# A change to a kernel

A Trainium2 kernel in raw Bass. Each change is traced through the code before it is run; then its result is given, and at the end why.

## The inputs

From the reference program:

~~~python
kernel_name = 'mk_macaron_d1_jaxref_r8_15e8fd'
_drawn_inputs = setup_inputs
def setup_inputs(seed: int=0):
    np.random.seed(seed)
    _w = jnp.asarray
    def _L0_attn_setup():
        import jax, jax.numpy as jnp
        import numpy as np
        D_MODEL = 128
        N_HEADS = 16
        WINDOW = 32
        SEQ = 512
        BATCH = 1
        NEG_INF = -1e+30
        key = jax.random.key(seed)
        ks = jax.random.split(key, 5)
        scale = 0.02
        inp = {'x': jax.random.normal(ks[0], (BATCH, SEQ, D_MODEL), jnp.float32)}
        for i, name in enumerate(['Wq', 'Wk', 'Wv', 'Wo']):
            inp[name] = jax.random.normal(ks[1 + i], (D_MODEL, D_MODEL), jnp.float32) * scale
        for name in ['bq', 'bk', 'bv', 'bo']:
            inp[name] = jnp.zeros((D_MODEL,), jnp.float32)
        return inp
    _L0_attn_in = _L0_attn_setup()
    def _L0_ffn_setup():
        import jax, jax.numpy as jnp
        import numpy as np
        D_MODEL = 128
        D_FF = 512
        NUM_EXPERTS = 8
        key = jax.random.key(seed)
        ks = jax.random.split(key, 8)
        scale_in = 1.0 / np.sqrt(D_MODEL)
        scale_ff = 1.0 / np.sqrt(D_FF)
        x = jax.random.normal(ks[0], (4, 256, D_MODEL), dtype=jnp.float32)
        gate_w = jax.random.uniform(ks[1], (NUM_EXPERTS, D_MODEL), jnp.float32, -scale_in, scale_in)
        gate_b = jax.random.uniform(ks[2], (NUM_EXPERTS,), jnp.float32, -scale_in, scale_in)
        expert_bias = jnp.zeros((NUM_EXPERTS,), dtype=jnp.float32)
        w1 = jax.random.uniform(ks[3], (NUM_EXPERTS, D_MODEL, D_FF), jnp.float32, -scale_in, scale_in)
        b1 = jax.random.uniform(ks[4], (NUM_EXPERTS, D_FF), jnp.float32, -scale_in, scale_in)
        w2 = jax.random.uniform(ks[5], (NUM_EXPERTS, D_FF, D_MODEL), jnp.float32, -scale_ff, scale_ff)
        b2 = jax.random.uniform(ks[6], (NUM_EXPERTS, D_MODEL), jnp.float32, -scale_ff, scale_ff)
        return {'x': x, 'gate_w': gate_w, 'gate_b': gate_b, 'expert_bias': expert_bias, 'w1': w1, 'b1': b1, 'w2': w2, 'b2': b2}
    _L0_ffn_in = _L0_ffn_setup()
    _d = {'L0_attn_x': _L0_attn_in['x'], 'L0_attn_Wq': _L0_attn_in['Wq'], 'L0_attn_bq': _L0_attn_in['bq'], 'L0_attn_Wk': _L0_attn_in['Wk'], 'L0_attn_bk': _L0_attn_in['bk'], 'L0_attn_Wv': _L0_attn_in['Wv'], 'L0_attn_bv': _L0_attn_in['bv'], 'L0_attn_Wo': _L0_attn_in['Wo'], 'L0_attn_bo': _L0_attn_in['bo'], 'L0_ffn_gate_w': _L0_ffn_in['gate_w'], 'L0_ffn_gate_b': _L0_ffn_in['gate_b'], 'L0_ffn_expert_bias': _L0_ffn_in['expert_bias'], 'L0_ffn_w1': _L0_ffn_in['w1'], 'L0_ffn_b1': _L0_ffn_in['b1'], 'L0_ffn_w2': _L0_ffn_in['w2'], 'L0_ffn_b2': _L0_ffn_in['b2']}
    _x0 = _d['L0_attn_x']
    _d['L0_attn_x'] = jax.random.normal(jax.random.fold_in(jax.random.key(seed), 1), (16, 256, 128), dtype=_x0.dtype)
    del _x0
    return _d
def setup_inputs(seed=0):
    import zlib
    import numpy as np
    out = dict(_drawn_inputs(seed))
    spreads = {'L0_attn_bq': (0.0, 0.8),
     'L0_attn_bk': (0.0, 0.8),
     'L0_attn_bv': (0.0, 0.301),
     'L0_attn_bo': (0.0, 0.1),
     'L0_ffn_expert_bias': (0.0, 0.1)}
    factors = {'L0_attn_Wq': 8.0, 'L0_attn_Wk': 8.0, 'L0_attn_Wv': 3.79}
    for name, (base, spread) in spreads.items():
        noise = np.random.default_rng([zlib.crc32(name.encode()), seed]).standard_normal(out[name].shape)
        drawn = base * np.exp(spread * noise) if base else spread * noise
        out[name] = jnp.asarray(drawn.astype(out[name].dtype))
    for name, factor in factors.items():
        out[name] = (out[name] * factor).astype(out[name].dtype)
    return out
~~~

## The kernel

This version passes the check below. Parts that the changes do not touch are left out, as marked.

~~~python
from contextlib import ExitStack
import numpy as np
import concourse.bass as bass
from concourse import mybir
F32 = mybir.dt.float32
BF16 = mybir.dt.bfloat16
I32 = mybir.dt.int32
ALU = mybir.AluOpType
ACT = mybir.ActivationFunctionType
AX = mybir.AxisListType
P = 128
BATCH, SEQ, D = 16, 256, 128
HEADS, HD, WINDOW = 16, 8, 32
EXPERTS, DFF = 8, 512
# ... lines 15 to 17 left out
TILES = TOKENS // P
HALF_TILES = TILES // 2
HALF_TOKENS = TOKENS // 2
GROUP = 4
GATES0 = TILES // GROUP
def gates(I):
    return (I + 1) * GATES0 // 2 if I < 2 else GATES0 + (I - 1) * BATCH // 2
FTILES = (HALF_TOKENS + EXPERTS * (P - 1)) // P
FLOOPS, FREST = divmod(FTILES, 4)
assert FREST == 3
EBITS = 3
EDIGITS = 24 // EBITS
EWORDS = -(-FTILES // EDIGITS)
FC = DFF // P
QB = 32
# ... lines 33 to 45 stand in the diff
def constants():
    c = np.zeros((P, N_CONSTS), np.float32)
    def put(name, a):
        at, n = CONSTS[name]
        c[:, at:at + n] = np.broadcast_to(a, (P, n))
    p = np.arange(P)
    q, k = (p % QB)[:, None], np.arange(2 * QB)[None, :]
    allowed = np.where(k < QB, k > q, k - QB <= q)
    block = np.where(allowed, 0.0, NEG)
    no_previous = np.where(allowed & (k >= QB), 0.0, NEG)
    put("ident", np.eye(P))
# ... lines 57 to 63 stand in the diff
    put("tile_steps", (P * np.arange(HALF_TILES))[None, :])
    put("earlier_expert", (e[None, :] < e[:, None]).reshape(1, -1))
    put("tile_number", np.arange(EWORDS * EDIGITS)[None, :])
    put("digit", (float(EXPERTS) ** np.arange(EDIGITS))[None, :])
# ... lines 68 to 72 left out
def wait(eng, sem, value):
    if isinstance(value, int) and value <= 0:
        return
    eng.wait_ge(sem, value)
# ... lines 77 to 90 left out
        top = self.words[1:]
# ... lines 92 to 105 left out
        self.eng, self.sem, self.base, self.k = eng, sem, 0, 0
    def then(self, ins):
        self.k += 1
        ins.then_inc(self.sem, 1)
        self.eng.wait_ge(self.sem, self.base + self.k)
# ... lines 111 to 115 left out
def macaron(nc, x, Wq, bq, Wk, bk, Wv, bv, Wo, bo, gate_w, gate_b, expert_bias, w1, b1, w2, b2, consts, ids, out):
    with ExitStack() as ctx:
        def sb(name, shape, dt=F32):
            return ctx.enter_context(nc.sbuf_tensor(name, shape, dt))
        def sem(name):
            return ctx.enter_context(nc.semaphore(name))
        X = sb("X", [P, TILES, D])
        XN = sb("XN", [P, TILES, D])
# ... lines 124 to 128 left out
        WQ, WK, WV, WO = (sb(n, [P, D]) for n in ("WQ", "WK", "WV", "WO"))
        BQKV = sb("BQKV", [P, 3])
# ... lines 131 to 133 left out
        C = sb("C", [P, N_CONSTS])
        def const(name):
# ... lines 136 to 144 stand in the diff
        GN = sb("GN", [P, 2, GROUP, D])
        GT = sb("GT", [P, 2, GROUP * D])
        L = sb("L", [P, TILES, EXPERTS])
        L0 = sb("L0", [P, GROUP, EXPERTS])
# ... lines 149 to 176 left out
        ys = sb("ys", [P, 4, D])
        IDS = sb("IDS", [P, (HALF_TILES + FTILES) * ID_RUN], I32)
        token_of = sb("token_of", [P, FTILES, ID_RUN], I32)
# ... lines 180 to 198 stand in the diff
        ids_d = nc.dram_tensor("sorted_ids", [FTILES * P, ID_RUN], I32, kind="Internal").ap()
        y_d = nc.dram_tensor("y_by_token", [HALF_TOKENS + FTILES * P, D], F32, kind="Internal").ap()
        x_loaded = [sem(f"x_loaded{g}") for g in range(4)]
        w_gate = sem("w_gate_loaded")
        w_attention = sem("w_attention_loaded")
# ... lines 204 to 208 left out
        const_ready = sem("const_ready")
        bufs_zeroed = sem("bufs_zeroed")
        dve_step = sem("dve_step")
        norm_waits = sem("norm_waits")
# ... lines 213 to 216 left out
        x_mid = sem("x_after_ffn")
# ... lines 218 to 220 left out
        gn_ready = sem("gn_ready")
        gx_full = sem("gx_full")
        gt_ready = sem("gt_ready")
        gl_full = sem("gl_full")
        gl_done = sem("gl_done")
# ... lines 226 to 248 left out
        an_ready = sem("an_ready")
        at_full = sem("at_full")
        at_ready = sem("at_ready")
        qk_full = sem("qk_full")
        qk_ready = sem("qk_ready")
# ... lines 254 to 263 stand in the diff
        o_read = sem("o_read")
        N_GATE, N_ATTENTION = 5, 7
# ... lines 266 to 273 left out
        def store_out(eng, q):
            eng.wait_ge(dve_phase, 5 + q)
            o_t = out.rearrange("b s d -> (b s) d").rearrange("(t p) d -> p t d", p=P)
            eng.dma_start(o_t[:, 4 * q:4 * q + 4, :], X[:, 4 * q:4 * q + 4, :]).then_inc(out_stored, 16)
        @block.sync
        def _(sp):
# ... lines 280 to 303 left out
            def store(I, j, s):
                if I == 3:
                    return
                sp.wait_ge(y_ready, done(I * FTILES + j))
                sp.dma_start(ys_d[I % 2][bass.ds(j * P, P), :], ys[:, s, :]).then_inc(y_stored[s], 16)
            def begin_ffn(I):
                if I == 2:
                    for q in range(4):
                        sp.wait_ge(gathered[0][q], 64)
                if I == 3:
                    for s in range(4):
                        sp.wait_ge(y_scattered[s], ID_SCATTERS)
                    sp.dma_start(token_of[:], ids_d.rearrange("(j p) w -> p j w", p=P)).then_inc(token_of_loaded, 16)
                sp.wait_ge(scattered[I], 16 * HALF_TILES)
# ... lines 318 to 323 stand in the diff
                    for s in range(4):
                        load(I, i * 4 + 4 + s, s)
                        store(I, i * 4 + s, s)
                for j in range(FTILES - FREST - 4, FTILES):
                    if j + 4 < FTILES:
                        load(I, j + 4, j % 4)
                    if j == FTILES - 2 and I in (0, 2):
# ... lines 331 to 336 stand in the diff
            for s in range(4):
                sp.wait_ge(y_scattered[s], ID_SCATTERS + transfers(1, s, 4, 0))
            for q in range(4):
                rows = slice(q * 4 * P, (q + 1) * 4 * P)
                sp.dma_start(YG[:, HALF_TILES + 4 * q:HALF_TILES + 4 * q + 4, :],
                             y_d[rows, :].rearrange("(t p) d -> p t d", p=P)).then_inc(y_back[q], 16)
            sp.wait_ge(out_stored, 16 * 8)
        @block.gpsimd
# ... lines 345 to 360 stand in the diff
                        out=xs_d[I % 2], out_offset=bass.IndirectOffsetOnAxis(ap=slot[I][:, t:t + 1], axis=0),
                        in_=XN[:, (I % 2) * HALF_TILES + t, :], in_offset=None).then_inc(scattered[I], 16)
# ... lines 363 to 370 left out
            def rsqrt(first, n, norm):
                tiles = slice(first, first + n)
                pool.wait_ge(mv_ready, norm + 1)
                chain.then(pool.tensor_tensor(var_eps[:, tiles], mv[:, tiles, 1], eps[:, tiles], ALU.add))
                return pool.tensor_tensor(rstd[:, tiles], var_eps[:, tiles], minus_half[:, tiles], ALU.pow)
            def normalised(dst, b, k):
                pool.sem_inc(pool_waits, 1)
                chain.then(pool.tensor_tensor(dst, x_of(b), mv[:, k:k + 2, 0:1].broadcast_to([P, 2, D]), ALU.subtract))
                return pool.tensor_tensor(dst, dst, rstd[:, k:k + 2].unsqueeze(2).broadcast_to([P, 2, D]), ALU.mult)
            def x_of(b):
# ... lines 381 to 400 stand in the diff
                                       ALU.add).then_inc(bo_added, 1)
            for h in range(2):
# ... lines 403 to 410 stand in the diff
                        for q in range(4):
                            pool.wait_ge(gathered[I][q], 64)
                if b == FIRST_STEP:
# ... lines 414 to 436 left out
        def _(act):
# ... lines 438 to 444 left out
            def gate_turned(G, s, tile, n, bank):
                act.wait_ge(gn_ready, G + 1)
                nc.scalar.copy(XN[:, bass.ds(tile, n), :], GN[:, s, 0:n, :])
                act.wait_ge(gx_full, G + 1)
                act.wait_ge(gl_full, AHEAD + G - 1)
                nc.scalar.copy(GT[:, s, 0:n * D], PS[:, bank, 0:n * D]).then_inc(gt_ready, 1)
            def ffn(I):
# ... lines 452 to 488 left out
                relu(j + 2, 0, e.next(2))
                act.sem_inc(act_phase, 1)
# ... lines 491 to 539 stand in the diff
                gate_turned(G, G % 2, G * GROUP, GROUP, GATE_X_B[G % 2])
            act.wait_ge(w_ffn, 64)
            nc.scalar.mul(B2[:], B2[:], 0.5).then_inc(b2_halved, 1)
            act.sem_inc(act_phase, 1)
# ... lines 544 to 549 stand in the diff
            ffn(3)
# ... lines 551 to 553 left out
        def _(dve):
            chain = Chain(dve, dve_step)
            e = Experts(dve, "dve")
            for c in (w1_ready, hb_ready, y_ready, gl_done):
                dve.sem_inc(c, AHEAD)
            for s in range(4):
                dve.sem_inc(y_stored[s], 16)
            def prepare_constants():
                def repeated(name, n):
                    return const(name).unsqueeze(1).broadcast_to([P, n, 2 * QB])
# ... lines 564 to 574 stand in the diff
                dve.sem_inc(norm_waits, 1)
                for t in range(k, k + n):
                    last = nc.vector.bn_aggr(mv[:, t, :], stats[:, t, :])
                return last
            def tile_statistics(tile, k):
                return nc.vector.bn_stats(stats[:, k, :], X[:, bass.ds(tile, 1), :].rearrange("p o d -> p (o d)"))
            def half_statistics(h):
                for t in range(HALF_TILES):
                    tile = h * HALF_TILES + t
                    if tile % (TILES // 4) == 0:
                        dve.wait_ge(x_loaded[tile // (TILES // 4)], 16)
                        dve.sem_inc(norm_waits, 1)
                    last = nc.vector.bn_stats(stats[:, tile, :], X[:, tile, :])
                chain.then(last)
                statistics(h * HALF_TILES, HALF_TILES).then_inc(mv_ready, 1)
            def gate_norm(G):
                dve.wait_ge(gt_ready, AHEAD + G - 1)
                for t in range(GROUP):
                    tile = G * GROUP + t
# ... lines 594 to 603 stand in the diff
                                        ALU.add).then_inc(gl_done, 1)
            def route(I, meanwhile=lambda: None):
                shape = [P, HALF_TILES, EXPERTS]
                logits = L[:, (I % 2) * HALF_TILES:(I % 2 + 1) * HALF_TILES, :]
                dve.wait_ge(gl_done, AHEAD + gates(I))
# ... lines 609 to 635 left out
                    r_ge[:], const("tile_number").unsqueeze(2).broadcast_to([P, EWORDS * EDIGITS, EXPERTS]),
# ... lines 637 to 688 left out
                add_b2(j + 2, 2, FLOOPS, e.next(2))
# ... lines 690 to 753 stand in the diff
            def ffn_ahead(I):
                def ahead():
                    dve.sem_inc(dve_phase, 1)
                    begin_ffn(I)
                return ahead
            for h in range(2):
                dve.wait_ge(rstd_ready, h + 1)
                first, end = h * GATES0 // 2, (h + 1) * GATES0 // 2
                gate_norm(first)
                gate_norm(first + 1)
                for G in range(first, end):
                    if G + 2 < end:
                        gate_norm(G + 2)
                    dve.wait_ge(gl_done, AHEAD + G)
# ... lines 768 to 786 left out
            def first_half():
                for q in range(4):
                    dve.wait_ge(gathered[2][q], 64)
                    add_ffn(4 * q, 4).then_inc(dve_phase, 1)
            ffn(3, first_half)
            for q in range(4):
                dve.wait_ge(y_back[q], 16)
                add_ffn(HALF_TILES + 4 * q, 4).then_inc(dve_phase, 1)
        @block.tensor
        def _(pe):
            for c in (xt_full, ha_full, hb_full, y_full, gl_full):
# ... lines 798 to 812 stand in the diff
                pe.wait_ge(oh_ready, I + 1)
                pe.wait_ge(gl_done, AHEAD + gates(I))
# ... lines 815 to 818 left out
                for k in range(HALF_TILES):
                    last = mm(PS[:, BANK_DVE, P:P + EXPERTS], ones_b[:], oh[:, k * EXPERTS:(k + 1) * EXPERTS],
                              start=False, stop=(k == HALF_TILES - 1))
                last.then_inc(rank_full, 1)
            def ffn(I):
# ... lines 824 to 836 left out
                def down(j, s):
# ... lines 838 to 841 left out
                    for c in range(FC):
                        last = mm(PS[:, Y_B[s], 0:D], hT[:, s, c, :], w2s[:, s, c, :],
# ... lines 844 to 860 left out
                down(j + 2, 0)
# ... lines 862 to 952 stand in the diff
                first, end = h * GATES0 // 2, (h + 1) * GATES0 // 2
                for G in range(first, end + 1):
                    if G < end:
                        pe.wait_ge(gt_ready, AHEAD + G - 1)
                        gate_turn(G, G % 2, GROUP, GATE_X_B[G % 2])
                    if G > first:
                        pe.wait_ge(gl_done, AHEAD + G - 2)
# ... lines 960 to 969 left out
            def after_loop():
# ... lines 971 to 976 stand in the diff
            pe.wait_ge(act_phase, 4)
# ... lines 978 to 985 stand in the diff
def attention_schedule(eng, step, chain=None, steps=0, before=lambda b: None, after_loop=lambda: None,
                       after=lambda b: None, first=FIRST_STEP):
# ... lines 988 to 995 left out
    with eng.Fori(0, count) as i:
        if chain:
            chain.enter(i, 2 * steps)
        for s in range(2):
            step(i * 2 + (LOOP[0] + s), s, lambda k: True)
        if chain:
            chain.leave(count)
# ... lines 1003 to 1009 stand in the diff
        "L0_ffn_b1", "L0_ffn_w2", "L0_ffn_b2"]
# ... lines 1011 to 1028 left out
~~~

## The check

Each version is built for the chip and then run in the instruction-level simulator with its race detector on. The run must end, and the outputs must be finite and agree with the reference within bounds. A version can fail by a data race, a semaphore race, a deadlock, NaN or inf, wrong values, a read of memory that it has not written, or a refusal by the build. The simulator fills memory that was never written with NaN and refuses most reads of bytes that still belong to an earlier tile.

## Change 1, to the kernel above

~~~diff
--- before.py
+++ after.py
@@ -33,13 +33,15 @@
 NQB = SEQ // QB
 G4 = HEADS // 4
 KPAD = QB + SEQ
+VW = QB + 4
 SCALE = float(HD) ** -0.5
 AHEAD = 4
 CONSTS = {}
 _at = 0
-for _name, _n in (("ident", P), ("mask", 2 * QB), ("mask_first", 2 * QB), ("head_col", 4), ("head_row_bd", P),
+for _name, _n in (("ident", P), ("mask", 2 * QB), ("mask_first", 2 * QB), ("head_col", 4),
                   ("before", P), ("rank_down", EXPERTS), ("tile_steps", HALF_TILES),
-                  ("earlier_expert", EXPERTS * EXPERTS), ("tile_number", EWORDS * EDIGITS), ("digit", EDIGITS)):
+                  ("earlier_expert", EXPERTS * EXPERTS), ("tile_number", EWORDS * EDIGITS), ("digit", EDIGITS),
+                  ("repeated", P), ("previous", QB), ("quarter_col", 4)):
     CONSTS[_name] = (_at, _n)
     _at += _n
 N_CONSTS = _at
@@ -57,7 +59,9 @@
     put("mask", block)
     put("mask_first", no_previous)
     put("head_col", (p[:, None] // HD) % 4 == np.arange(4)[None, :])
-    put("head_row_bd", (p[None, :] // HD) % 4 == p[:, None] // QB)
+    put("repeated", p[None, :] % QB == (p % QB)[:, None])
+    put("previous", (p % QB)[:, None] > np.arange(QB)[None, :])
+    put("quarter_col", (p // QB)[:, None] == np.arange(4)[None, :])
     put("before", p[:, None] < p[None, :])
     e = np.arange(EXPERTS)
     put("rank_down", (EXPERTS - e)[None, :])
@@ -136,9 +140,8 @@
             at, n = CONSTS[name]
             return C[:, at:at + n]
         ident = const("ident")
-        ident_b = sb("ident_b", [P, P], BF16)
-        mask_b = sb("mask_b", [P, 512], BF16)
-        mask_first_b = sb("mask_first_b", [P, 512], BF16)
+        repeated_b = sb("repeated_b", [P, P], BF16)
+        mask_b = sb("mask_b", [P, NQB * 2 * QB], BF16)
         before_b = sb("before_b", [P, P], BF16)
         ones_b = sb("ones_b", [P, P], BF16)
         BQM = sb("BQM", [P, 4])
@@ -180,19 +183,22 @@
         zeros = sb("zeros", [P, D])
         AN = sb("AN", [P, 2, 2, D])
         AT = sb("AT", [P, 2, SEQ])
-        QH = sb("QH", [P, 2, 4, SEQ])
-        KG = sb("KG", [P, 2, G4, KPAD])
-        VB = sb("VB", [P, 2, NQB, P])
-        top = sb("top", [P, 2, 16])
-        E = sb("E", [P, 2, 16 * 2 * QB])
-        PT = sb("PT", [P, 2, (NQB + 1) * 256])
-        rden = sb("rden", [P, SEQ])
-        ON = sb("ON", [P, SEQ])
+        QH = sb("QH", [P, 2, NQB, 4 * QB])
+        KS = sb("KS", [P, 2, KPAD])
+        WVX = sb("WVX", [P, 4, 3, QB])
+        VB = sb("VB", [P, 2, NQB * 2 * G4, VW])
+        top = sb("top", [P, G4 * NQB])
+        E = sb("E", [P, 2, G4 * NQB, QB])
+        PT = sb("PT", [P, 2, G4 * NQB, QB])
+        PU = sb("PU", [P, 2, G4 * NQB, QB])
+        rden = sb("rden", [P, 2 * G4, 4])
+        ON = sb("ON", [P, 2, D])
         OT = sb("OT", [P, SEQ])
         PS = ctx.enter_context(nc.psum_tensor("PS", [P, 8, 512], F32))
         BANK_ACT, BANK_DVE = 6, 7
         GATE_X_B, GATE_L_B = (BANK_ACT, 0), (BANK_DVE, 1)
-        ND = (4, 5)
+        TURN_B, QK_B, V_B, O_B = 4, 5, 6, 7
+        LOGITS_AT = 2 * G4 * VW
         XT_B, HA_B, HB_B, Y_B = (0, 1), (2, 3), (4, 5), (6, 7)
         xs_d = [nc.dram_tensor(f"sorted_x{h}", [FTILES * P, D], F32, kind="Internal").ap() for h in range(2)]
         ys_d = [nc.dram_tensor(f"sorted_y{h}", [FTILES * P, D], F32, kind="Internal").ap() for h in range(2)]
@@ -254,10 +260,16 @@
         v_full = sem("v_full")
         v_ready = sem("v_ready")
         s_full = sem("scores_full")
+        s_half = sem("scores_of_previous_copied")
+        s_read = sem("scores_packed")
         s_ready = sem("scores_ready")
         e_ready = sem("exp_ready")
         pt_ready = sem("probs_turned")
+        pu_ready = sem("probs_of_previous")
         pv_full = sem("pv_full")
+        ot_full = sem("ot_full")
+        xn_copied = [sem(f"xn_copied{s}") for s in range(2)]
+        weights_turned = sem("value_weights_ready")
         on_ready = sem("normalised_ready")
         ot_ready = sem("ot_ready")
         o_full = sem("o_full")
@@ -318,6 +330,11 @@
                 sp.wait_ge(xt_full, done(I * FTILES - 1))
                 for s in range(4):
                     load(I, s, s)
+            def keep_normed():
+                with sp.Fori(0, BATCH // 2) as i:
+                    for s in range(2):
+                        sp.wait_ge(gn_ready, i * 2 + (GATES0 + s + 1))
+                        sp.dma_start(XN[:, bass.ds(i * 4 + 2 * s, 2), :], GN[:, s, 0:2]).then_inc(xn_copied[s], 16)
             begin_ffn(0)
             for I in range(4):
                 with sp.Fori(0, FLOOPS - 1) as i:
@@ -331,6 +348,7 @@
                         begin_ffn(I + 1)
                     store(I, j, j % 4)
                 if I == 1:
+                    keep_normed()
                     begin_ffn(2)
             for q in range(4):
                 store_out(sp, q)
@@ -345,16 +363,22 @@
         def _(pool):
             pool.memset(zeros[:], 0.0).then_inc(zeros_ready, 1)
             chain = Chain(pool, pool_step)
+            for s in range(2):
+                pool.sem_inc(xn_copied[s], 16)
             pool.memset(ones_b[:], 1.0)
             pool.memset(eps[:], EPS)
             chain.then(pool.memset(minus_half[:], -0.5))
             pool.memset(VB[:], 0.0)
-            pool.memset(KG[:], 0.0).then_inc(bufs_zeroed, 1)
+            pool.memset(KS[:], 0.0).then_inc(bufs_zeroed, 1)
             def spread(k, n):
                 return range(HALF_TILES * k // n, HALF_TILES * (k + 1) // n)
             def scatter(I, tiles):
                 pool.wait_ge(slots_ready, I + 1)
-                pool.wait_ge(gt_ready, AHEAD + gates(I))
+                if I < 2:
+                    pool.wait_ge(gt_ready, AHEAD + gates(I))
+                else:
+                    for s in range(2):
+                        pool.wait_ge(xn_copied[s], 16 + 64 * (I - 1))
                 pool.wait_ge(pads_zeroed[I % 2], 16)
                 for t in tiles:
                     pool.indirect_dma_start(
@@ -381,20 +405,27 @@
                 return X[:, bass.ds(b * 2, 2), :]
             def add_ffn(b):
                 pool.tensor_tensor(x_of(b), x_of(b), YG[:, bass.ds(b * 2, 2), :], ALU.add).then_inc(x_mid, 1)
+            def mask_previous(b, s):
+                pool.wait_ge(pt_ready, b + 1)
+                wait(pool, pv_full, b - 1)
+                pool.tensor_tensor(PU[:, s], PT[:, s], const("previous").unsqueeze(1).broadcast_to([P, G4 * NQB, QB]),
+                                   ALU.mult).then_inc(pu_ready, 1)
             def step(b, s, have):
-                if have(3) and not (isinstance(b, int) and b < 0):
-                    add_ffn(b + 3)
-                if not have(3) and not have(-1):
+                if have(-1):
+                    mask_previous(b - 1, 1 - s)
+                if have(4) and not (isinstance(b, int) and b < 0):
+                    add_ffn(b + 4)
+                if not have(3) and not have(-3):
                     return
-                chain.then(rsqrt(4 * s, 4, b + (2 - FIRST_STEP)))
-                if have(-1):
-                    pool.wait_ge(gt_ready, AHEAD + GATES0 + b - 2)
+                o = 1 - s
+                chain.then(rsqrt(4 * o, 4, b + (1 - FIRST_STEP)))
+                if have(-3):
+                    wait(pool, gx_full, GATES0 + b - 4 if have(-5) else 0)
+                    wait(pool, xn_copied[o], b * 8 - (8 + 8 * o) if have(-5) else 0)
+                    normalised(GN[:, o, 0:2], b - 3, 4 * o + 2).then_inc(gn_ready, 1)
                 if have(3):
                     wait(pool, at_full, b + 2)
-                if have(-1):
-                    normalised(GN[:, 1 - s, 0:2], b - 1, 4 * s + 2).then_inc(gn_ready, 1)
-                if have(3):
-                    normalised(AN[:, 1 - s], b + 3, 4 * s).then_inc(an_ready, 1)
+                    normalised(AN[:, o], b + 3, 4 * o).then_inc(an_ready, 1)
                     pool.wait_ge(an_ready, b + 4)
                     pool.sem_inc(pool_waits, 1)
                     pool.tensor_tensor(x_of(b + 3), x_of(b + 3), BO[:].unsqueeze(1).broadcast_to([P, 2, D]),
@@ -403,8 +434,16 @@
                 rsqrt(h * HALF_TILES, HALF_TILES, h).then_inc(rstd_ready, 1)
             for I in range(2):
                 scatter(I, range(HALF_TILES))
+            pool.wait_ge(w_attention, 16 * N_ATTENTION)
+            pool.wait_ge(const_ready, 1)
+            wv = WV[:].rearrange("p (g r j) -> p r g j", r=4, j=HD)
+            for t, sign in enumerate((-1.0, 1.0, 1.0)):
+                for r in range(4):
+                    pool.tensor_scalar(WVX[:, r, t, :].rearrange("p (g j) -> p g j", j=HD), wv[:, r], sign, None, ALU.mult)
+            chain.then(pool.tensor_copy(VB[:, :, :, QB:VW].rearrange("p s m h -> p (s m) h"),
+                                        const("quarter_col").unsqueeze(1).broadcast_to([P, 2 * NQB * 2 * G4, 4])))
+            pool.sem_inc(weights_turned, 1)
             gather(0, range(HALF_TILES))
-            pool.wait_ge(w_attention, 16 * N_ATTENTION)
             def before(b):
                 for first, I in ((FIRST_STEP, 0), (LOOP[0], 1)):
                     if b == first:
@@ -491,49 +530,58 @@
             def at_copy(b, s):
                 act.wait_ge(at_full, b + 1)
                 wait(act, v_full, b - 1)
-                nc.scalar.copy(AT[:, s, :], PS[:, BANK_ACT, 0:SEQ]).then_inc(at_ready, 1)
+                nc.scalar.copy(AT[:, s, :], PS[:, TURN_B, 0:SEQ]).then_inc(at_ready, 1)
             def qk_copy(b, s):
                 act.wait_ge(qk_full, b + 1)
-                wait(act, s_full, 2 * b - 2)
+                wait(act, s_full, b - 1)
                 for h in range(4):
-                    nc.scalar.activation(QH[:, s, h, :], PS[:, BANK_ACT, 0:SEQ], ACT.Identity,
+                    nc.scalar.activation(QH[:, s, :, h * QB:(h + 1) * QB],
+                                         PS[:, QK_B, 0:SEQ].rearrange("p (k q) -> p k q", q=QB), ACT.Identity,
                                          bias=BQM[:, h:h + 1], scale=const("head_col")[:, h:h + 1])
-                for g in range(G4):
-                    r = slice(32 * g, 32 * g + 32)
-                    last = nc.scalar.activation(KG[r, s, g, QB:KPAD], PS[r, BANK_ACT, SEQ:2 * SEQ], ACT.Identity,
-                                                bias=BQKV[r, 1:2])
-                last.then_inc(qk_ready, 1)
-            def exp(b, u):
-                act.wait_ge(s_ready, 2 * b + u + 1)
-                nc.scalar.activation(E[:, u, :], E[:, u, :], ACT.Exp, scale=SCALE).then_inc(e_ready, 1)
+                nc.scalar.activation(KS[:, s, QB:KPAD], PS[:, QK_B, SEQ:2 * SEQ], ACT.Identity,
+                                     bias=BQKV[:, 1:2]).then_inc(qk_ready, 1)
+            def copy_previous(b, s):
+                act.wait_ge(s_full, b + 1)
+                wait(act, pt_ready, b - 1)
+                nc.scalar.copy(E[:, s], PS[:, 0:G4, :].rearrange("p g (m w k) -> p (g m) w k", w=2, k=QB)[:, :, 0, :]
+                               ).then_inc(s_half, 1)
+            def exp(b, s):
+                act.wait_ge(s_ready, b + 1)
+                e2 = E[:, s].rearrange("p m k -> p (m k)")
+                nc.scalar.activation(e2, e2, ACT.Exp, scale=SCALE).then_inc(e_ready, 1)
+            def gate_copy(b, s, beside):
+                act.wait_ge(gx_full, GATES0 + b + 1)
+                if beside:
+                    act.wait_ge(ot_full, b + 3)
+                act.wait_ge(gl_full, AHEAD + GATES0 + b - 1)
+                nc.scalar.copy(GT[:, s, 0:2 * D], PS[:, TURN_B, SEQ:2 * SEQ]).then_inc(gt_ready, 1)
             def ot_bias(b):
-                act.wait_ge(on_ready, b + 1)
+                act.wait_ge(ot_full, b + 1)
                 wait(act, o_full, b)
-                nc.scalar.activation(OT[:], ON[:], ACT.Identity, bias=BQKV[:, 2:3]).then_inc(ot_ready, 1)
+                nc.scalar.activation(OT[:], PS[:, TURN_B, 0:SEQ], ACT.Identity, bias=BQKV[:, 2:3]).then_inc(ot_ready, 1)
             def values(b, s):
                 act.wait_ge(v_full, b + 1)
                 wait(act, pv_full, b - 1)
                 for r in range(4):
                     rows = slice(32 * r, 32 * r + 32)
-                    last = nc.scalar.copy(
-                        VB[rows, s].rearrange("p k (g r j) -> p (k g) r j", r=4, j=HD)[:, :, r, :],
-                        PS[rows, BANK_ACT, 2 * D:].rearrange("p (m j) -> p m j", j=HD))
+                    last = nc.scalar.copy(VB[rows, s, :, r * HD:(r + 1) * HD],
+                                          PS[rows, V_B, :].rearrange("p (m j) -> p m j", j=HD))
                 last.then_inc(v_ready, 1)
             def step(b, s, have):
                 if have(0):
-                    exp(b, 0)
-                if have(-2):
-                    gate_turned(GATES0 + b - 2, s, (b - 2) * 2, 2, BANK_ACT)
-                if have(1):
-                    values(b + 1, 1 - s)
-                if have(0):
-                    exp(b, 1)
+                    values(b, s)
                 if have(2):
                     at_copy(b + 2, s)
+                if have(1):
+                    copy_previous(b + 1, 1 - s)
+                if have(0):
+                    exp(b, s)
+                if have(2):
+                    qk_copy(b + 2, s)
+                if have(-3):
+                    gate_copy(b - 3, 1 - s, have(-1))
                 if have(-1):
                     ot_bias(b - 1)
-                if have(2):
-                    qk_copy(b + 2, s)
             act.wait_ge(const_ready, 1)
             act.wait_ge(bufs_zeroed, 1)
             for G in range(GATES0):
@@ -544,6 +592,7 @@
             ffn(0)
             ffn(1)
             act.wait_ge(w_attention, 16 * N_ATTENTION)
+            act.wait_ge(weights_turned, 1)
             attention_schedule(act, step)
             act.sem_inc(act_phase, 1)
             ffn(2)
@@ -564,11 +613,10 @@
                 def blocks(mask, at, n):
                     return mask[:, at * 2 * QB:(at + n) * 2 * QB].rearrange("p (m k) -> p m k", k=2 * QB)
                 dve.wait_ge(w_gate, 16 * N_GATE)
-                nc.vector.tensor_copy(ident_b[:], ident)
+                nc.vector.tensor_copy(repeated_b[:], const("repeated"))
                 nc.vector.tensor_copy(before_b[:], const("before"))
-                nc.vector.tensor_copy(blocks(mask_b, 0, 8), repeated("mask", 8))
-                nc.vector.tensor_copy(blocks(mask_first_b, 0, 4), repeated("mask_first", 4))
-                nc.vector.tensor_copy(blocks(mask_first_b, 4, 4), repeated("mask", 4))
+                nc.vector.tensor_copy(blocks(mask_b, 0, 1), repeated("mask_first", 1))
+                nc.vector.tensor_copy(blocks(mask_b, 1, NQB - 1), repeated("mask", NQB - 1))
                 nc.vector.tensor_scalar(BQM[:], const("head_col"), BQKV[:, 0:1], None,
                                         ALU.mult).then_inc(const_ready, 1)
             def statistics(k, n):
@@ -594,10 +642,10 @@
                     last = nc.vector.tensor_scalar(GN[:, G % 2, t, :], X[:, tile, :], mv[:, tile, 0:1],
                                                    rstd[:, tile:tile + 1], ALU.subtract, ALU.mult)
                 last.then_inc(gn_ready, 1)
-            def gate_logits(G, tile, n, bank):
+            def gate_logits(G, tile, n, bank, at=2 * D):
                 dve.wait_ge(gl_full, AHEAD + G + 1)
                 chain.then(nc.vector.tensor_tensor(
-                    L0[:, 0:n], PS[:, bank, 2 * D:2 * D + n * EXPERTS].rearrange("p (t e) -> p t e", t=n),
+                    L0[:, 0:n], PS[:, bank, at:at + n * EXPERTS].rearrange("p (t e) -> p t e", t=n),
                     GB[:, 0, :].unsqueeze(1).broadcast_to([P, n, EXPERTS]), ALU.add))
                 nc.vector.tensor_tensor(L[:, bass.ds(tile, n), :], L0[:, 0:n],
                                         GB[:, 1, :].unsqueeze(1).broadcast_to([P, n, EXPERTS]),
@@ -690,64 +738,67 @@
             def add_ffn(tile, n):
                 xt = X[:, tile:tile + n, :]
                 return nc.vector.tensor_tensor(xt, xt, YG[:, tile:tile + n, :], ALU.add)
-            def softmax(b, u):
-                sc = PS[:, 2 * u:2 * u + 2, :].rearrange("p k (m n) -> p (k m) n", n=2 * QB)
-                dve.wait_ge(s_full, 2 * b + u + 1)
-                chain.then(nc.vector.tensor_reduce(top[:, u, :], sc, AX.X, ALU.max))
-                nc.vector.tensor_tensor(E[:, u, :].rearrange("p (m n) -> p m n", n=2 * QB), sc,
-                                        top[:, u, :].unsqueeze(2).broadcast_to([P, 16, 2 * QB]),
+            def pack(b, s):
+                sc = PS[:, 0:G4, :].rearrange("p g (m w k) -> p (g m) w k", w=2, k=QB)
+                dve.wait_ge(s_half, b + 1)
+                nc.vector.tensor_tensor(E[:, s], E[:, s], sc[:, :, 1, :], ALU.max).then_inc(s_read, 1)
+            def subtract_max(b, s):
+                dve.wait_ge(s_read, b + 1)
+                dve.sem_inc(norm_waits, 1)
+                chain.then(nc.vector.tensor_reduce(top[:], E[:, s], AX.X, ALU.max))
+                nc.vector.tensor_tensor(E[:, s], E[:, s], top[:].unsqueeze(2).broadcast_to([P, G4 * NQB, QB]),
                                         ALU.subtract).then_inc(s_ready, 1)
-            def turn(b, s, u):
-                dve.wait_ge(e_ready, 2 * b + u + 1)
+            def turn(b, s):
+                dve.wait_ge(e_ready, b + 1)
                 wait(dve, pv_full, b - 1)
-                at = 4 * u * 256 + QB
-                dst = PT[:, s, :]
-                dst = bass.AP(dst.tensor, dst.offset + at, [dst.ap[0], [2 * QB, 16], [256 - QB, 2], [1, QB]])
-                nc.vector.transpose(dst, E[:, u, :].rearrange("p (m k n) -> p m k n", k=2, n=QB)).then_inc(pt_ready, 1)
-            def normalise(b, s):
+                nc.vector.transpose(PT[:, s], E[:, s]).then_inc(pt_ready, 1)
+            def normalise(b):
+                sums = PS[:, O_B, 0:2 * G4 * VW].rearrange("p (m w) -> p m w", w=VW)
                 dve.wait_ge(pv_full, b + 1)
-                chain.then(nc.vector.reciprocal(rden[:], PS[:, ND[s], SEQ:2 * SEQ]))
-                wait(dve, ot_ready, b)
-                nc.vector.tensor_tensor(ON[:], PS[:, ND[s], 0:SEQ], rden[:], ALU.mult).then_inc(on_ready, 1)
+                chain.then(nc.vector.reciprocal(rden[:], sums[:, :, QB:VW]))
+                wait(dve, ot_full, b)
+                nc.vector.tensor_tensor(ON[:].rearrange("p u (g h j) -> p (u g) h j", g=G4, j=HD),
+                                        sums[:, :, 0:QB].rearrange("p m (h j) -> p m h j", j=HD),
+                                        rden[:].unsqueeze(3).broadcast_to([P, 2 * G4, 4, HD]),
+                                        ALU.mult).then_inc(on_ready, 1)
             def residual(b):
                 dve.wait_ge(o_full, b + 1)
                 dve.wait_ge(bo_added, b + 1)
                 xt = X[:, bass.ds(b * 2, 2), :]
-                nc.vector.tensor_tensor(xt, xt, PS[:, BANK_DVE, 0:2 * D].rearrange("p (t n) -> p t n", t=2),
+                nc.vector.tensor_tensor(xt, xt, PS[:, O_B, 0:2 * D].rearrange("p (t n) -> p t n", t=2),
                                         ALU.add).then_inc(o_read, 1)
             def step(b, s, have):
                 if have(0):
-                    softmax(b, 0)
-                    softmax(b, 1)
-                if have(-1):
-                    normalise(b - 1, 1 - s)
+                    pack(b, s)
+                if have(-4):
+                    dve.wait_ge(gl_full, AHEAD + GATES0 + b - 3)
+                if have(-2):
+                    residual(b - 2)
+                if have(-4):
+                    gate_logits(GATES0 + b - 4, (b - 4) * 2, 2, O_B, LOGITS_AT)
                 if have(0):
-                    turn(b, s, 0)
-                if have(3):
-                    dve.wait_ge(x_mid, b + 4)
+                    subtract_max(b, s)
+                if have(4):
+                    dve.wait_ge(x_mid, b + 5)
                     dve.sem_inc(norm_waits, 1)
                     for t in range(2):
-                        last = tile_statistics((b + 3) * 2 + t, 4 * s + t)
-                if have(0):
-                    turn(b, s, 1)
+                        last = tile_statistics((b + 4) * 2 + t, 4 * s + t)
                 if have(-2):
-                    dve.wait_ge(gl_full, AHEAD + GATES0 + b - 1)
-                if have(-1):
-                    residual(b - 1)
-                if have(-2):
-                    gate_logits(GATES0 + b - 2, (b - 2) * 2, 2, BANK_DVE)
-                if have(-1):
-                    dve.wait_ge(o_read, b)
+                    dve.wait_ge(o_read, b - 1)
                     dve.sem_inc(norm_waits, 1)
                     for t in range(2):
-                        last = tile_statistics((b - 1) * 2 + t, 4 * s + 2 + t)
-                if have(3) or have(-1):
+                        last = tile_statistics((b - 2) * 2 + t, 4 * s + 2 + t)
+                if have(4) or have(-2):
                     chain.then(last)
-                    wait(dve, an_ready, min(b + 2, BATCH) if isinstance(b, int) else b + 2)
-                    if have(-3):
-                        dve.wait_ge(gn_ready, GATES0 + b - 2)
-                    first, end = 0 if have(3) else 2, 4 if have(-1) else 2
+                    wait(dve, an_ready, min(b + 3, BATCH) if isinstance(b, int) else b + 3)
+                    if have(-4):
+                        dve.wait_ge(gn_ready, GATES0 + b - 3)
+                    first, end = 0 if have(4) else 2, 4 if have(-2) else 2
                     statistics(4 * s + first, end - first).then_inc(mv_ready, 1)
+                if have(-1):
+                    normalise(b - 1)
+                if have(0):
+                    turn(b, s)
             half_statistics(0)
             half_statistics(1)
             prepare_constants()
@@ -798,15 +849,15 @@
                 pe.sem_inc(c, AHEAD)
             def mm(*a, **k):
                 return nc.tensor.matmul(*a, skip_group_check=True, **k)
-            def gate_turn(G, s, n, bank):
+            def gate_turn(G, s, n, bank, at=0):
                 pe.wait_ge(gn_ready, G + 1)
                 for t in range(n):
-                    last = nc.tensor.transpose(PS[:, bank, t * P:(t + 1) * P], GN[:, s, t, :], ident)
+                    last = nc.tensor.transpose(PS[:, bank, at + t * P:at + (t + 1) * P], GN[:, s, t, :], ident)
                 last.then_inc(gx_full, 1)
-            def gate_mm(G, s, n, bank):
+            def gate_mm(G, s, n, bank, at=2 * D):
                 pe.wait_ge(gt_ready, AHEAD + G + 1)
                 for t in range(n):
-                    last = mm(PS[:, bank, 2 * D + t * EXPERTS:2 * D + (t + 1) * EXPERTS], GT[:, s, t * P:(t + 1) * P],
+                    last = mm(PS[:, bank, at + t * EXPERTS:at + (t + 1) * EXPERTS], GT[:, s, t * P:(t + 1) * P],
                               GW[:], start=True, stop=True)
                 last.then_inc(gl_full, 1)
             def route(I):
@@ -862,91 +913,103 @@
             def turn_a(b, s):
                 pe.wait_ge(an_ready, b + 1)
                 for t in range(2):
-                    last = nc.tensor.transpose(PS[:, BANK_ACT, t * P:(t + 1) * P], AN[:, s, t, :], ident)
+                    last = nc.tensor.transpose(PS[:, TURN_B, t * P:(t + 1) * P], AN[:, s, t, :], ident)
                 last.then_inc(at_full, 1)
             def project_qk(b, s):
                 pe.wait_ge(at_ready, b + 1)
-                mm(PS[:, BANK_ACT, 0:SEQ], WQ[:], AT[:, s, :], start=True, stop=True)
-                mm(PS[:, BANK_ACT, SEQ:2 * SEQ], WK[:], AT[:, s, :], start=True, stop=True).then_inc(qk_full, 1)
+                mm(PS[:, QK_B, 0:SEQ], WQ[:], AT[:, s, :], start=True, stop=True)
+                mm(PS[:, QK_B, SEQ:2 * SEQ], WK[:], AT[:, s, :], start=True, stop=True).then_inc(qk_full, 1)
             def project_v(b, s):
-                pe.wait_ge(at_ready, b + 1)
                 for k in range(NQB):
+                    n = 3 if k + 1 < NQB else 2
                     for r in range(4):
-                        last = mm(PS[32 * r:32 * r + 32, BANK_ACT, 2 * D + k * 32:2 * D + (k + 1) * 32],
-                                  AT[:, s, k * QB:(k + 1) * QB],
-                                  WV[:].rearrange("p (g r j) -> p g r j", r=4, j=HD)[:, :, r, :],
-                                  start=True, stop=True)
+                        last = mm(PS[32 * r:32 * r + 32, V_B, 2 * k * QB:(2 * k + n) * QB],
+                                  AT[:, s, k * QB:(k + 1) * QB], WVX[:, r, 0:n, :].rearrange("p t c -> p (t c)"),
+                                  start=(k == 0), stop=True)
                 last.then_inc(v_full, 1)
-            def scores(b, s, u):
+            def scores(b, s):
                 pe.wait_ge(qk_ready, b + 1)
-                wait(pe, s_ready, 2 * b + u - 1)
-                for k in range(2):
-                    mask = mask_first_b if u == 0 and k == 0 else mask_b
-                    mm(PS[:, 2 * u + k, :], ident_b[:], mask[:], start=True, stop=False)
-                    for c in range(2):
-                        q = QB * (4 * u + 2 * k + c)
-                        for h in range(4):
-                            last = mm(PS[32 * h:32 * h + 32, 2 * u + k, 256 * c:256 * c + 256],
-                                      QH[:, s, h, q:q + QB], KG[:, s, :, q:q + 2 * QB], start=False, stop=True)
+                wait(pe, s_read, b)
+                for g in range(G4):
+                    r = slice(32 * g, 32 * g + 32)
+                    mm(PS[:, g, :], repeated_b[r, :], mask_b[r, :], start=True, stop=False)
+                for k in range(NQB):
+                    for g in range(G4):
+                        r = slice(32 * g, 32 * g + 32)
+                        last = mm(PS[:, g, 2 * k * QB:2 * (k + 1) * QB], QH[r, s, k, :],
+                                  KS[r, s, k * QB:(k + 2) * QB], start=False, stop=True)
                 last.then_inc(s_full, 1)
-            def weigh(b, s, u):
-                pe.wait_ge(pt_ready, 2 * b + u + 1)
+            def weigh(b, s):
+                pe.wait_ge(pt_ready, b + 1)
+                pe.wait_ge(pu_ready, b + 1)
                 pe.wait_ge(v_ready, b + 1)
-                if u == 0:
-                    wait(pe, on_ready, b - 1)
-                for kb in (range(3) if u == 0 else range(3, NQB)):
-                    n = min(2 * QB, SEQ - kb * QB)
+                for u in range(2):
                     for g in range(G4):
-                        rhs = PT[:, s, (kb + 1) * 256 + g * 64:(kb + 1) * 256 + g * 64 + n]
-                        r = slice(32 * g, 32 * g + 32)
-                        mm(PS[r, ND[s], kb * QB:kb * QB + n], VB[:, s, kb, r], rhs, start=(kb == 0), stop=False)
-                        last = mm(PS[r, ND[s], SEQ + kb * QB:SEQ + kb * QB + n], bd_ones(g), rhs, start=False,
-                                  stop=True)
-                if u == 1:
-                    last.then_inc(pv_full, 1)
-            def bd_ones(g):
-                return const("head_row_bd")[:, 32 * g:32 * g + 32]
+                        at = (u * G4 + g) * VW
+                        for c in range(4):
+                            k = 4 * u + c
+                            last = mm(PS[32 * c:32 * c + 32, O_B, at:at + VW], PT[:, s, g * NQB + k, :],
+                                      VB[:, s, (2 * k + 1) * G4 + g, :], start=True, stop=(k == 0))
+                        for c in range(4):
+                            k = 4 * u + c
+                            if k:
+                                last = mm(PS[32 * c:32 * c + 32, O_B, at:at + QB], PU[:, s, g * NQB + k, :],
+                                          VB[:, s, 2 * k * G4 + g, 0:QB], start=False, stop=True)
+                last.then_inc(pv_full, 1)
+            def turn_o(b):
+                pe.wait_ge(on_ready, b + 1)
+                for t in range(2):
+                    last = nc.tensor.transpose(PS[:, TURN_B, t * P:(t + 1) * P], ON[:, t, :], ident)
+                last.then_inc(ot_full, 1)
             def project_o(b):
                 pe.wait_ge(ot_ready, b + 1)
                 for t in range(2):
-                    last = mm(PS[:, BANK_DVE, t * D:(t + 1) * D], OT[:, t * P:(t + 1) * P], WO[:],
+                    last = mm(PS[:, O_B, t * D:(t + 1) * D], OT[:, t * P:(t + 1) * P], WO[:],
                               start=True, stop=True)
                 last.then_inc(o_full, 1)
             def step(b, s, have):
-                if have(-1):
-                    weigh(b - 1, 1 - s, 1)
-                if have(1) or have(-2):
-                    wait(pe, qk_ready, b + 2 if have(1) else BATCH)
-                first = isinstance(b, int) and b < 0
-                if first and have(1):
-                    scores(b + 1, 1 - s, 0)
-                if have(1):
-                    project_v(b + 1, 1 - s)
+                if have(-3) and (have(-2) or have(-4)):
+                    pe.wait_ge(o_read, b - 2)
+                if have(-5) and (have(-2) or have(-4)):
+                    pe.wait_ge(gl_done, AHEAD + GATES0 + b - 4)
                 if have(-2):
-                    wait(pe, gt_ready, AHEAD + GATES0 + b - 2)
-                    gate_turn(GATES0 + b - 2, s, 2, BANK_ACT)
-                if have(1) and not first:
-                    scores(b + 1, 1 - s, 0)
+                    pe.wait_ge(on_ready, b - 1)
+                    project_o(b - 2)
+                if have(-4):
+                    gate_mm(GATES0 + b - 4, s, 2, O_B, LOGITS_AT)
                 if have(2):
-                    if have(-2):
-                        pe.wait_ge(gt_ready, AHEAD + GATES0 + b - 1)
-                    if have(1):
-                        pe.wait_ge(v_ready, b + 2)
+                    wait(pe, ot_ready, b - 1 if have(-2) else 0)
                     turn_a(b + 2, s)
                 if have(1):
-                    scores(b + 1, 1 - s, 1)
+                    scores(b + 1, 1 - s)
+                if have(2):
+                    wait(pe, qk_ready, b + 2 if have(1) else 0)
+                    project_qk(b + 2, s)
                 if have(-1):
-                    wait(pe, o_read, b - 1)
-                    wait(pe, gl_done, AHEAD + GATES0 + b - 2)
-                    project_o(b - 1)
-                if have(-2):
-                    if not have(-1):
-                        pe.wait_ge(gl_done, AHEAD + GATES0 + b - 2)
-                    gate_mm(GATES0 + b - 2, s, 2, BANK_DVE)
-                if have(2):
-                    project_qk(b + 2, s)
-                if have(0):
-                    weigh(b, s, 0)
+                    if have(-2):
+                        pe.wait_ge(o_read, b - 1)
+                    if have(-4):
+                        pe.wait_ge(gl_done, AHEAD + GATES0 + b - 3)
+                    wait(pe, on_ready, b - 1 if have(-2) else 0)
+                    weigh(b - 1, 1 - s)
+                if have(1):
+                    pe.wait_ge(at_ready, b + 2)
+                    wait(pe, v_ready, b + 1 if have(0) else 0)
+                    project_v(b + 1, 1 - s)
+                if have(-3):
+                    if have(2):
+                        pe.wait_ge(at_ready, b + 3)
+                    elif have(-2):
+                        pe.wait_ge(ot_ready, b - 1)
+                    else:
+                        pe.wait_ge(gt_ready, AHEAD + GATES0 + b - 3)
+                    gate_turn(GATES0 + b - 3, 1 - s, 2, TURN_B, SEQ)
+                if have(-1):
+                    if have(2):
+                        pe.wait_ge(at_ready, b + 3)
+                    elif have(-2):
+                        pe.wait_ge(ot_ready, b - 1)
+                    turn_o(b - 1)
             pe.wait_ge(w_gate, 16 * N_GATE)
             pe.wait_ge(const_ready, 1)
             for h in range(2):
@@ -971,6 +1034,7 @@
                 route(2)
                 pe.wait_ge(dve_phase, 3)
             pe.wait_ge(w_attention, 16 * N_ATTENTION)
+            pe.wait_ge(weights_turned, 1)
             attention_schedule(pe, step, after_loop=after_loop)
             pe.wait_ge(gl_done, AHEAD + GATES0 + BATCH)
             route(3)
@@ -978,8 +1042,8 @@
             pe.wait_ge(dve_phase, 4)
             ffn(2)
             ffn(3)
-FIRST_STEP, LAST_STEP = -3, BATCH + 2
-LOOP = (2, BATCH - 4)
+FIRST_STEP, LAST_STEP = -4, BATCH + 4
+LOOP = (4, BATCH - 4)
 FFN_STEPS = -1
 def straight_step(step, b):
     step(b, b % 2, lambda k: 0 <= b + k < BATCH)
@@ -1003,7 +1067,7 @@
     after_loop()
     for b in range(LOOP[1], LAST_STEP):
         straight(b)
-STEPS_OF_DVE = 5
+STEPS_OF_DVE = 4
 STEPS_OF_POOL = 4
 _INS = ["L0_attn_x", "L0_attn_Wq", "L0_attn_bq", "L0_attn_Wk", "L0_attn_bk", "L0_attn_Wv", "L0_attn_bv",
         "L0_attn_Wo", "L0_attn_bo", "L0_ffn_gate_w", "L0_ffn_gate_b", "L0_ffn_expert_bias", "L0_ffn_w1",
~~~

### Trace

1. The diff in order.
 - Constants: adds `VW=36`; `repeated`, `previous` and `quarter_col` replace `head_row_bd`.
 - SBUF: `repeated_b`, one `mask_b`, `KS`, `WVX`, a wider `VB`, `PU`, and new shapes for `QH`, `E`, `PT`, `rden`, `ON`.
 - PSUM: `TURN_B, QK_B, V_B, O_B` = 4, 5, 6, 7, and logits at column 288.
 - Semaphores: `s_half`, `s_read`, `pu_ready`, `ot_full`, `xn_copied`, `weights_turned`.
 - sync: `keep_normed`. Pool: scatter waits, `mask_previous`, the `WVX` build, a shifted step.
 - ScalarE: packing copy, gate copy, values. VectorE: `pack`, `normalise`, a reordered step. TensorE: new projections, scores, weigh, turn and step.
 - Schedule: `FIRST_STEP=-4`, `LAST_STEP=20`, `LOOP=(4,12)`, `STEPS_OF_DVE=4`.

2. Space. `KG` 9216 bytes becomes `KS` 2304. `VB` goes 8192 to 18432. `PT` goes 18432 to 8192, and `PU` adds 8192. `rden` falls 896, `WVX` adds 1536, the masks fall 1024, `C` adds 144. The net is +1040 bytes per partition, which is small.

3. Does packing keep the right scores? For position j the previous block is allowed when j>q and the current one when j<=q, so `ALU.max` keeps the one unmasked score. In block 0, `mask_first` masks the whole previous half, and j>q stays near NEG and exponentiates to 0. `repeated_b[r,:]` is 32x128 and repeats the mask rows over four heads. Row tile g writes only bank g, so the Trainium skill's PSUM rule against different row tiles in one bank is kept.

4. Are the values right? `project_v` at k=0 writes columns 0:96 as -v0, v0, v0. k=1 writes 64:160, adding -v1 to block 2. k=7 writes 448:512. Block 2k holds v(k-1)-v(k) and block 2k+1 holds v(k). `start=(k == 0)` clears each quadrant's bits once, for each r; fresh columns are then overwritten and shared ones added, as the skill's PSUM page states.

5. In `weigh`, each (u,g) issues starts for c=0..3, then the PU additions. In quadrant c no other start falls between a start and its addition. PU keeps j>q, so the sum is PT·v(k)+PU·(v(k-1)-v(k)), as wanted. `VB` columns 32:36 give four head sums. Column 32u·4+32c+q of tokens matches `ON[:,u]` at partition 32c+q, and g,h,j reproduces the feature order. `bv` is added after normalisation, which is valid because probabilities sum to 1.

6. First writers. `VB` and `KS` are zeroed by Pool; ScalarE waits on `bufs_zeroed`. The 4 extra columns and `WVX` are covered by `weights_turned`, raised after a chain wait; TensorE waits on it. Pool waits on `w_attention` and `const_ready` before reading `WV` and `C`. `KS` columns 0:32 stay zero.

7. Bank 4. In step b TensorE does `turn_a(b+2)` after `ot_ready >= b-1`, `gate_turn(b-3)` and `turn_o(b-1)` after `at_ready >= b+3`. ScalarE's `gate_copy(b-3)` waits for `ot_full >= b`, so it does not read while `turn_o` writes. The next `turn_a` needs `ot_ready >= b`, which follows the gate copy. Tail: b=14 uses ot_ready 13; b=17 uses 16; b=18 uses `gt_ready >= AHEAD+23`, which `gate_copy(14)` supplies. At b=-1, `turn_a(1)` has no `ot_ready` wait, but `project_qk(0)` already waited for `at_ready >= 1`. Closed.

8. Bank 7. `project_o(b-2)` follows on_ready b-1 and o_read b-2. VectorE waits for `gl_full` of `gate_mm(b-4)` before `residual`. `weigh(b-1)` waits for o_read b-1 and for gl_done of b-4. Middle trip b=8: project_o(6), gate_mm(4), residual(6), logits(4), weigh(7), normalise(7), each ordered. At b=18 `o_read >= 16` and at b=19 `gl_done >= AHEAD+23` cover the rest. Route(2) after the loop needs gl_done AHEAD+16, and `gate_logits` of index 7 runs in step 11, exactly enough; its first lines are left out.

9. Bank 5 waits qk_ready, bank 6 waits v_ready, banks 0 to 3 wait s_read of the previous block, which itself follows `s_half`. Slot reuse: `E` by pt_ready b-1, `PT`, `PU` and `VB` by pv_full b-1, `AT` by v_full, `ON` by ot_full, `OT` by o_full. Pool's reading of `PT` is inside pv_full through `pu_ready`.

10. `xn_copied`: can two DMAs share one count? The overwrite at step b waits 8b-8-8o. b=4, o=1 gives 16, the initial increment. b=5, o=0 gives 32, the copy of block 0. b=6, o=1 gives 32, the copy of block 1. The next copy on that slot needs the new `gn_ready`, so one is in flight per semaphore, as the skill's DMA page asks. Scatter waits 80 and 144: four and eight copies. `XN` reuse follows `scattered[0]` and `[1]` on sync. Preamble reads of `GN` are covered by gt_ready in scatter(1).

11. Statistics counts. VectorE step -4 brings mv_ready to 3; Pool step -3 waits b+6=3 and takes o=0, the slot VectorE wrote. At b=11 it waits 17, given by step 10. `an_ready >= b+3` and `gn_ready >= GATES0+b-3` protect `mv`. Chains: VectorE has reduce, logits, bn_stats and reciprocal, 4; Pool has 2 in rsqrt and 2 normalised, 4.

12. Is there a cycle within one step? Pack(b) feeds scores(b+1); residual(b-2) feeds weigh(b-1); weigh feeds normalise, turn_o, gate_copy and ot_bias. exp(b) needs subtract_max(b), which precedes the `x_mid` and normalise waits. `mask_previous(b-1)` needs turn(b-1), from the previous step. Every edge goes forward.

13. The loop claims all blocks exist for b=4..11: b+4 reaches 15, b-4 starts at 0. `add_ffn(8)` at b=4 coincides with the second gather wait at `LOOP[0]`. The first additions, blocks 0 to 3, stand in left-out lines under `if b == FIRST_STEP`; their count is not judged.

14. No fault follows from printed lines. The riskiest new access is `gate_copy` on bank 4 beside `turn_o`, closed by `act.wait_ge(ot_full, b + 3)`. The forecast is a pass, with residual doubt in left-out prologue lines.

Verdict before the run: it passes the check (chance of passing: 79 in 100).

### Result

The version passed the check. It also gave the right result on a Trainium2 chip.

## Why change 1 passed

A near version failed with a semaphore race:

~~~text
SemaphoreRace: Pool (I-1065) waits for semaphore $198 xn_copied >= 80, which can be met by SP (I-336) (incremented it to 80) and also by SP (I-348) (incremented it to 96): on hardware the wait may pass after either.
~~~

From that version to this one:

~~~diff
--- before.py
+++ after.py
@@ -269,5 +269,5 @@
         pv_full = sem("pv_full")
         ot_full = sem("ot_full")
-        xn_copied = sem("xn_copied")
+        xn_copied = [sem(f"xn_copied{s}") for s in range(2)]
         weights_turned = sem("value_weights_ready")
         on_ready = sem("normalised_ready")
@@ -335,5 +335,5 @@
                     for s in range(2):
                         sp.wait_ge(gn_ready, i * 2 + (GATES0 + s + 1))
-                        sp.dma_start(XN[:, bass.ds(i * 4 + 2 * s, 2), :], GN[:, s, 0:2]).then_inc(xn_copied, 16)
+                        sp.dma_start(XN[:, bass.ds(i * 4 + 2 * s, 2), :], GN[:, s, 0:2]).then_inc(xn_copied[s], 16)
             begin_ffn(0)
             for I in range(4):
@@ -364,5 +364,6 @@
             pool.memset(zeros[:], 0.0).then_inc(zeros_ready, 1)
             chain = Chain(pool, pool_step)
-            pool.sem_inc(xn_copied, 16 * AHEAD)
+            for s in range(2):
+                pool.sem_inc(xn_copied[s], 16)
             pool.memset(ones_b[:], 1.0)
             pool.memset(eps[:], EPS)
@@ -377,5 +378,6 @@
                     pool.wait_ge(gt_ready, AHEAD + gates(I))
                 else:
-                    pool.wait_ge(xn_copied, 16 * (AHEAD + gates(I) - GATES0))
+                    for s in range(2):
+                        pool.wait_ge(xn_copied[s], 16 + 64 * (I - 1))
                 pool.wait_ge(pads_zeroed[I % 2], 16)
                 for t in tiles:
@@ -420,5 +422,5 @@
                 if have(-3):
                     wait(pool, gx_full, GATES0 + b - 4 if have(-5) else 0)
-                    wait(pool, xn_copied, b * 16 if have(-5) else 0)
+                    wait(pool, xn_copied[o], b * 8 - (8 + 8 * o) if have(-5) else 0)
                     normalised(GN[:, o, 0:2], b - 3, 4 * o + 2).then_inc(gn_ready, 1)
                 if have(3):
~~~

The fragile place is reuse of the two `GN` slots while `keep_normed` copies them to `XN` by DMA. The DMA page of the Trainium skill decides it: two DMAs in flight that share a semaphore can fill each other's count, so where a wait counts only one of them, each slot in flight needs its own.

The near version had one `xn_copied`, started at 64, and Pool waited `b * 16`. At b=5 that is 80, meant to say that block 0's copy is done. Block 1's copy may already be in flight, because at b=4 the wait is for 64, the initial value. Either completion can supply the increment. The message says this: I-1065 waits for 80 and can be met by I-336 or I-348. That these are step 5 and the copies of blocks 0 and 1 is likely; the ids are not mapped to lines. On a chip, `normalised` could overwrite `GN` slot 0 while its copy still reads (not run).

Here `.then_inc(xn_copied[s], 16)` counts per slot and Pool waits `b * 8 - (8 + 8 * o)`. b=5, o=0 gives 32: 16 at the start plus block 0's copy. b=6, o=1 gives 32 for block 1. Pool writes a slot only after that wait, and the next copy waits for the new `gn_ready`, so each semaphore has one DMA in flight. Scatter waits 80 and 144 on both, four and eight copies each.

The trace in hindsight. The forecast was right. Step 10 decided it: it asked whether two DMAs can share one count and recounted the waits 16, 32, 32, 80 and 144, which hold. Step 14 ranked `gate_copy` beside `turn_o` as the riskiest access; the near version's failure lay instead in the counts of step 10. One remark is false: step 8 says of route(2) that its first lines are left out, but both `route` functions print the wait for `gl_done` at `AHEAD + gates(I)`, and only later lines are left out. The step's count of AHEAD+16 holds. Step 13's doubt about the left-out first additions of blocks 0 to 3 is settled by the passing run for the simulator, and the output on the chip was right as well. That point could not be closed from printed lines.

To carry over. When a change adds DMAs that read alternating buffer slots, check for each wait that every DMA on its semaphore that it does not count is issued after the wait, or after the DMAs that it counts have completed. Recount each wait per slot from the initial increment.
